# A change to a kernel

A Trainium2 kernel in raw Bass. Each change is traced through the code before it is run; then its result is given, and at the end why.

## The inputs

From the reference program:

~~~python
kernel_name = 'mk_decoder_postln_d1_seqx_r4_3dcf20'
~~~

The reference program's inputs, by name, type and shape:

~~~text
x: float32 [128, 128, 256]
ctx_768: float32 [128, 128, 192]
mask_BxS_bf1: bool [128, 128]
mask_BxS2_bf1: bool [128, 128]
L0_attn_in_proj_w: float32 [1024, 256]
L0_attn_conv_w: float32 [512, 1, 4]
L0_attn_conv_b: float32 [512]
L0_attn_x_proj_w: float32 [96, 512]
L0_attn_dt_proj_w: float32 [512, 64]
L0_attn_dt_proj_b: float32 [512]
L0_attn_A_log: float32 [512, 16]
L0_attn_D: float32 [512]
L0_attn_out_proj_w: float32 [256, 512]
L0_xattn_Wq: float32 [256, 128]
L0_xattn_Wk: float32 [192, 128]
L0_xattn_Wv: float32 [192, 256]
L0_xattn_W_film_in: float32 [256, 512]
L0_xattn_b_film_in: float32 [512]
L0_xattn_W_film_out: float32 [256, 512]
L0_xattn_b_film_out: float32 [512]
L0_xattn_g_norm_in: float32 [256]
L0_xattn_b_norm_in: float32 [256]
L0_xattn_g_norm_out: float32 [256]
L0_xattn_b_norm_out: float32 [256]
L0_xattn_g_ffn: float32 [256]
L0_xattn_b_ffn: float32 [256]
L0_xattn_W1: float32 [256, 1024]
L0_xattn_b1: float32 [1024]
L0_xattn_W2: float32 [1024, 256]
L0_xattn_b2: float32 [256]
L0_xattn_log_dt: float32 [256]
L0_xattn_A_re: float32 [256, 64]
L0_xattn_A_im: float32 [256, 64]
L0_xattn_C_re: float32 [256, 64]
L0_xattn_C_im: float32 [256, 64]
L0_xattn_D_skip: float32 [256]
L0_xattn_mod_gate: float32 []
L0_ffn_mix_kernel: float32 [3, 256]
L0_ffn_W1: float32 [9, 256, 64]
L0_ffn_b1: float32 [9, 64]
L0_ffn_W2: float32 [9, 64, 256]
L0_ffn_b2: float32 [9, 256]
L0_ffn_Wo1: float32 [256, 64]
L0_ffn_bo1: float32 [64]
L0_ffn_Wo2: float32 [64, 9]
L0_ffn_bo2: float32 [9]
L0_ffn_gamma: float32 [256]
L0_ffn_beta: float32 [256]
~~~

## The kernel

This version passes the check below. Parts that the changes do not touch are left out, as marked.

~~~python
from contextlib import ExitStack
import concourse.bass as bass
from concourse import mybir
ALU = mybir.AluOpType
ACT = mybir.ActivationFunctionType
AX = mybir.AxisListType
F32 = mybir.dt.float32
BF16 = mybir.dt.bfloat16
U8 = mybir.dt.uint8
P = 128
L = 128
D = 256
DH = D // P
DG = 64
DI = 512
C = DI // P
NS = 16
R = 64
G = 4
T = G * L
CTX = 192
CT2 = CTX - P
H = 4
HD = 32
TOPK = 32
KR = TOPK // 8
MOD = 1024
EPS = 1e-5
SM = 64
HID = 1024
NP_ = 9
DM = D // 4
RING = 8
SUM_LAG = 4
POOL_LAG = 4
ACT_AHEAD = 3
PE_AHEAD = 1
PAIRS = 4
BC_AT = 15
Y_AT = 2
GATE_AT = 4
NEG = -3.0e38
OFF = -1.0e30
GD = 8
TOEP = 4
SCAN_COLS = 16896
KEPT = 2
QC = 5
V_CONVW, V_CONVB, V_DTB, V_D, V_ALOG = 0, 16, 20, 24, 28
V_B1, V_MIX, V_FB1, V_BO1, NV = 92, 100, 106, 111, 112
W_GIN, W_BIN, W_GFFN, W_BFFN, W_B2, W_GOUT, W_BOUT, W_GAM, W_BET = range(9)
NW = 9 * D + 1
PER = dict(
# ... lines 54 to 64 left out
FRONT = ["xc0", "xc1", "xc2", "xc3", "z0", "z1", "z2", "z3", "si", "xp", "bt", "dt0", "dt1", "dt2", "dt3",
         "se", "sr", "sl", "ds0", "ds1", "ds2", "ds3", "sp0", "sp1", "sp2", "sp3", "tu0", "tu1", "tu2", "tu3"]
BACK = (["y3", "op0", "op1", "op2", "op3", "ln1", "mask", "rs1", "x1", "ln2", "rs2", "x1T", "qk"]
        + [s + str(b) for b in range(G) for s in ("sc", "tka", "tkb", "tkc", "tkd", "sm", "dg", "at")]
        + ["xa", "film0", "film1", "film2", "film3"])
PE_AT = dict(xc0=2, xc1=3, xc2=6, xc3=7, op0=8, op1=8, op2=9, op3=10, z0=13, z1=13, z2=14, x1T=17, z3=19, qk=21,
# ... lines 71 to 73 left out
ACT_AT = dict(xc0=5, y3=5, xc1=5, xc2=6, xc3=9, z0=12, x1=14, z1=14, z2=15, x1T=16, z3=19, qk=23, si=24, xp=26,
# ... lines 75 to 77 left out
DVE_AT = dict(xc0=4, xc1=4, xc2=5, xc3=6, ln1=12, ln2=18, tka0=24, tkb0=24, tkc0=24, tkd0=26, sm0=26, tka1=31,
              tkb1=32, tkc1=33, tkd1=34, sm1=35, tka2=38, sr=38, tkb2=39, tkc2=40, tkd2=41, sm2=42, tka3=46, tkb3=47,
              tkc3=48, tkd3=49, sm3=49, film0=57, film1=59, film2=62, film3=63)
POOL_AT = dict(mask=4, y3=6, rs1=15, rs2=21, sp0=45, sp1=48, sp2=53, sp3=59)
def steps_at(table, u, which):
    return [s for s, at in table.items() if at == u and s in which]
LAST_READ = dict(
    xc0=("conv", 1), xc1=("conv", 2), xc2=("conv", 3), xc3=("conv", 4),
# ... lines 86 to 93 left out
TILES = dict(op0=["o0"], op1=[], op2=["o1"], op3=[], x1T=["t0", "t1"], qk=["q", "k"], xa=["xa0", "xa1"],
             **{f"sc{b}": [] for b in range(G)}, **{f"at{b}": [f"a{b}"] for b in range(G)},
             **{f"film{b}": [f"f{b}"] for b in range(G)})
ORDER = [t for s in PE_AT for t in TILES.get(s, [s])]
BANK = {t: n % 2 for n, t in enumerate(ORDER)}
def is_front(tile):
    return tile in FRONT
def bank_before(tile, which):
    held = None
    for t in ORDER:
        if t == tile:
            return held
        if BANK[t] == BANK[tile] and is_front(t) in which:
            held = t
    return None
def through_pe(u):
    return u % 2 == 1
def state(u):
    n = u % NS
    return n // 2 + (NS // 2 if through_pe(u) else 0)
def halves_before(u):
    return u // 2
class Carve:
    def __init__(self, arena, start=0):
        self.arena, self.at = arena, start
    def f32(self, cols, rows=P):
        v = self.arena[0:rows, self.at:self.at + cols]
        self.at += cols
        assert self.at <= self.arena.shape[1], self.at
        return v
    def bf16(self, cols, rows=P):
        return self.f32((cols + 1) // 2, rows).bitcast(BF16)
    def u8(self, cols, rows=P):
        return self.f32((cols + 3) // 4, rows).bitcast(U8)
class Shared:
    def __init__(self, nc, arena, B):
        self.x_ld = [nc.alloc_semaphore(f"x_ld{g}") for g in range(D // DG)]
        self.t_ld = [nc.alloc_semaphore(f"toeplitz_ld{k}") for k in range(TOEP)]
        self.w3_ld = nc.alloc_semaphore("p3_w_ld")
# ... lines 133 to 141 left out
        self.w1 = cv.f32(DH * HID).rearrange("p (k e) -> p k e", k=DH)
        self.w2 = cv.f32(8 * D).rearrange("p (m d) -> p m d", m=8)
        self.wo1 = cv.f32(DH * 2 * DM).rearrange("p (k e) -> p k e", k=DH)
        self.wo2 = cv.f32(NP_, DM + 1)
        self.w1c = cv.f32(DH * (NP_ - 1) * DM).rearrange("p (k e) -> p k e", k=DH)
        self.w2c = cv.f32(QC * D).rearrange("p (q d) -> p q d", q=QC)
        self.vec = cv.f32(NV)
        self.wide = cv.f32(9 * D)
class Semaphores:
    def __init__(self, nc):
        self.nc, self.held = nc, []
    def named(self, name):
        self.held.append(self.nc.alloc_semaphore(name))
        return self.held[-1]
    def clear(self):
        self.nc.all_engine_barrier()
        self.nc.clear_and_free_semaphores(self.held)
        self.nc.all_engine_barrier()
        self.held = []
def decoder_layer(nc, i_, out, NB):
    B = NB * G
    x1_d = nc.dram_tensor("x1_scratch", [L, B, D], F32).ap()
    xa_d = nc.dram_tensor("xa_scratch", [CTX, B * L], F32).ap()
    xin_d = nc.dram_tensor("xin_scratch", [D // DG, L, B, DG], F32).ap()
    y_d = nc.dram_tensor("y_scratch", [D // DG, L, B, DG], F32).ap()
    bc_d = nc.dram_tensor("bc_scratch", [2 * NS, B * L], F32).ap()
    kr_d = nc.dram_tensor("kernel_scratch", [D, 2 * L], F32).ap()
    wf_d = nc.dram_tensor("film_scratch", [CTX + 1, MOD], F32).ap()
    with ExitStack() as ctx:
        arena = ctx.enter_context(nc.sbuf_tensor("arena", [P, 53200], F32))
        psum = ctx.enter_context(nc.psum_tensor("psum", [P, 8, 512], F32))
# ... lines 173 to 181 left out
def all_blocks(eng, iteration, NB):
    iteration(0, 0, True, False)
    if NB > 2:
        iteration(1, 1, True, True)
        if NB > 4:
            with eng.Fori(0, (NB - 4) // 2, 1) as q:
                iteration(q * 2 + 2, 0, True, True)
                iteration(q * 2 + 3, 1, True, True)
        iteration(NB - 2, 0, True, True)
    iteration(NB - 1, 1, False, True)
def identity(nc, eng, ident, sem):
    eng.memset(ident, 0.0).then_inc(sem, 1)
    eng.wait_ge(sem, 1)
    eng.affine_select(out=ident, in_=ident, compare_op=ALU.not_equal, fill=1.0, base=0,
                      pattern=[[-1, P]], channel_multiplier=1).then_inc(sem, 1)
def setup(nc, sems, i_, arena, psum, kr_d, wf_d):
    NE, NR, NG = 35, 16, 8
    TWO_PI = 6.283185307179586
    MAGIC = 12582912.0
# ... lines 201 to 203 left out
    PI = 3.1415925
    with ExitStack() as ctx:
        def sem(n):
            return sems.named(n)
# ... lines 208 to 259 left out
        def _(pool):
            pool.memset(zeros, 0.0).then_inc(zero_st, 1)
# ... lines 262 to 307 left out
            def link(ins):
                ins.then_inc(dve_step, 1)
                count[0] += 1
                dve.wait_ge(dve_step, count[0])
            def tt(o, x, y, op):
                link(dve.tensor_tensor(o, x, y, op))
# ... lines 314 to 396 left out
def pass1(nc, sems, i_, arena, psum, x1_d, xa_d, xin_d, wf_d, bc_d, kr_d, sh, NB):
    with ExitStack() as ctx:
        S = {n: sems.named(n) for n in PER}
# ... lines 400 to 439 left out
        BT = [cv.f32(G * 2 * NS).rearrange("p (b n) -> p b n", b=G) for _ in range(2)]
# ... lines 441 to 458 left out
        def uT(par, c):
            return uT5[:, c if c < C - 1 else C - 1 + par]
        def before(i, u, back):
            return (i, u - back) if u >= back else (i - 1, C * NS + u - back)
        def tile_ps(name):
            return side[:, BANK[name]]
        def seqs(v):
            return v.rearrange("p (b t) -> p b t", b=G)
        def need(eng, name, i, k):
            count = i * PER[name] + k
            if not isinstance(count, int) or count > 0:
                eng.wait_ge(S[name], count)
        def need_apart(eng, *what):
            counts = [(name, i * PER[name] + k) for name, i, k in what]
            counts = [(name, n if isinstance(n, int) else eng.to_reg(n)) for name, n in counts]
            eng.wait_ge(w_ld, 16 * N_W)
            for name, count in counts:
                if not isinstance(count, int) or count > 0:
                    eng.wait_ge(S[name], count)
        def which_steps(front, back):
            return (FRONT if front else []) + (BACK if back else [])
        N_W = 10
        block = ctx.enter_context(nc.Block())
        @block.sync
        def _(sp):
# ... lines 484 to 489 left out
            def load_xT(i):
                sp.dma_start(xT, i_["xT"][:, :, bass.ts(i, T)]).then_inc(S["ld_xT"], 16)
            def load_back(i):
                need(sp, "st_x1", i - 1, 16)
                need(sp, "xt_mm", i - 1, 2)
                need(sp, "film_mul", i - 1, G)
                sp.dma_start(x1, i_["x"][:, bass.ts(i, G), :]).then_inc(S["ld_x"], 16)
                need(sp, "xa_mm", i - 1, 2)
                sp.dma_start(ctxn, i_["ctx"][:, bass.ts(i, G), :]).then_inc(S["ld_ctx"], 16)
            def load_ahead(i):
                need_apart(sp, ("maskb", i - 1, 1), ("tmb", i - 1, 1), ("k_mm", i - 1, 1))
                sp.dma_start(tmask8, i_["tmask"][:, bass.ts(i, G)]).then_inc(S["ld_mask"], 16)
                sp.dma_start(mask8, i_["vmask"][0:1, bass.ts(i, T)].to_broadcast([P, T])).then_inc(S["ld_mask"], 16)
                sp.dma_start(ctxT0, i_["ctxT"][0:P, bass.ts(i, T)]).then_inc(S["ld_ctxT"], 16)
                sp.dma_start(ctxT1, i_["ctxT"][P:CTX, bass.ts(i, T)]).then_inc(S["ld_ctxT"], 16)
            def store_x1(i):
                need(sp, "x1", i, 4)
                sp.dma_start(x1_d[:, bass.ts(i, G), :], x1).then_inc(S["st_x1"], 16)
            def store_rest(i):
                need(sp, "xaT0", i, 1)
                sp.dma_start(xa_d[0:P, bass.ts(i, T)], xa0).then_inc(S["st_xa"], 16)
                need(sp, "xaT1", i, 1)
                sp.dma_start(xa_d[P:CTX, bass.ts(i, T)], xa1[0:CT2]).then_inc(S["st_xa"], 16)
            def store_xin(i):
                need(sp, "film", i, G)
                for g in range(D // DG):
                    sp.dma_start(xin_d[g][:, bass.ts(i, G), :], xn[:, :, g * DG:(g + 1) * DG])\
                      .then_inc(S["st_xin"], 16)
            def store_bc(i):
                need(sp, "bc", i, 1)
                sp.dma_start(bc_d[:, bass.ts(i, T)], bc).then_inc(S["st_bc"], 16)
            def load_b(i, k):
                if k == 0:
                    need_apart(sp, ("st_bc", i, 16), ("bx", i - 1, 26))
                else:
                    need(sp, "bx", i - 1, 24 + 2 * k + 2)
                sp.dma_start(Bb[:, 2 * k:2 * k + 2], bc_d[None, 2 * k:2 * k + 2, bass.ts(i, T)]
                             .to_broadcast([P, 2, T])).then_inc(S[f"ld_B{k}"], 16)
            def load_c(i, v):
                j, w = before(i, v * 2, PAIRS * 2)
                need(sp, "hc", j, w + 2)
                sp.dma_start(Cb[:, v % PAIRS], bc_d[None, NS + v % 8:2 * NS:NS // 2, bass.ts(i, T)]
                             .to_broadcast([P, 2, T])).then_inc(S[f"ld_C{v % PAIRS}"], 16)
            def iteration(i, ahead, front, back, older):
                for v in range(C * NS // 2):
                    load_c(i, v)
                    if v == 1 and older:
                        store_rest(i - 2)
                        store_xin(i - 2)
                    if v == 2:
                        if back:
                            load_back(i - 1)
                        load_b(i, 3)
                    if v == 10 and back:
                        store_x1(i - 1)
                    if v == 12 and ahead:
                        need(sp, "in_mm", i + 1, 8)
                        load_xT(i + 2)
                    if v == 16:
                        load_ahead(i)
                    if v == BC_AT and front:
                        store_bc(i + 1)
                    if v in (27, 29, 31) and front:
                        load_b(i + 1, (v - 27) // 2)
            load_xT(0)
# ... lines 555 to 584 left out
        def _(pe):
            def take_bank(name, i, i_other, which):
                prev = bank_before(name, which)
                if prev is not None:
                    j = i if is_front(prev) == is_front(name) else i_other
                    need(pe, LAST_READ[prev][0], j, LAST_READ[prev][1])
                else:
                    f = i if is_front(name) else i_other
                    b = i_other if is_front(name) else i
                    need(pe, "ut", f - 1, C)
                    need(pe, "film", b - 1, G)
            def step(name, i, par, other, which):
                def bank(tile):
                    take_bank(tile, i, other, which)
                    return tile_ps(tile)
                if name[:2] == "xc" or name[0] == "z":
                    c = int(name[-1])
                    e0 = c * P + (DI if name[0] == "z" else 0)
                    ps = bank(name)
# ... lines 604 to 614 left out
                elif name[:2] == "dt":
                    c = int(name[-1])
                    ps = bank(name)
                    if c == 0:
# ... lines 619 to 627 left out
                elif name[:2] == "tu":
                    c = int(name[-1])
                    ps = bank(name)
                    need(pe, "u", i, c + 1)
# ... lines 632 to 634 left out
                elif name[:2] == "ds":
                    c = int(name[-1])
                    ps = bank(name)
                    need(pe, "rest", i, 1)
# ... lines 639 to 643 left out
                elif name[:2] == "op":
                    b = int(name[-1])
                    ps = tile_ps(f"o{b // 2}") if b % 2 else bank(f"o{b // 2}")
                    if b == 0:
# ... lines 648 to 671 left out
                elif name[:2] == "sc":
                    b = int(name[-1])
                    ps = score
                    if b == 0:
# ... lines 676 to 689 left out
                elif name[:2] == "at":
                    b = int(name[-1])
                    ps = bank(f"a{b}")
                    need(pe, "scaled", i, b + 1)
# ... lines 694 to 706 left out
                elif name[:4] == "film":
                    b = int(name[-1])
                    ps = bank(f"f{b}")
                    if b == 0:
# ... lines 711 to 715 left out
            def spread_bx(i, u):
                v = u // 2
                need(pe, "bxt", i, v + 1)
                j, w = before(i, u, 4)
                need(pe, "scan", j, w + 1)
                for b in range(G):
                    mm = pe.transpose(bx_ps[:, v % 2, b * L:(b + 1) * L], bxt[:, v % 2, b * P:(b + 1) * P], ident)
                mm.then_inc(S["bxp"], 1)
            def sum_states(i, par, u):
                if u < 0:
                    i, par, u = i - 1, 1 - par, C * NS + u
                need(pe, "hc", i, u + 1)
                c, n = u // NS, u % NS
                if n == 0:
                    if c == 0:
                        need(pe, "y", i - 1, C)
                    else:
                        need(pe, "y", i, c)
                    pe.matmul(y_ps, diag_d[:, c], xs[par][:, c], start=True, stop=False)
                pe.matmul(y_ps, ident, ring[:, u % RING], start=False, stop=n == NS - 1).then_inc(S["nsum"], 1)
# ... lines 736 to 767 left out
        def _(act):
            def step(name, i, par):
                c = int(name[-1]) if name[-1].isdigit() else 0
                if name[:2] == "xc":
                    need(act, "in_mm", i, c + 1)
# ... lines 773 to 871 left out
            def read_y(i, c):
                need(act, "nsum", i, (c + 1) * NS)
                if c == 0:
                    need(act, "o_mm", i - 1, 2)
                act.copy(yg[:, c], y_ps).then_inc(S["y"], 1)
            def scale_bx(i, par, u):
                c, v = u // NS, u // 2
                need(act, "bt", i, 1)
                need(act, "ut", i, c + 1)
                need(act, "bxp", i, v - 1)
                for b in range(G):
                    a = act.activation(bxt[:, v % 2, b * P:(b + 1) * P], uT(par, c)[:, b * P:(b + 1) * P], ACT.Identity,
                                       scale=BT[par][:, b, state(u):state(u) + 1])
                a.then_inc(S["bxt"], 1)
            def iteration(i, par, front, back):
                names = which_steps(front, back)
                for u in range(C * NS):
# ... lines 889 to 897 left out
                    if through_pe(w):
                        if w < C * NS:
                            scale_bx(i, par, w)
                        elif front:
                            scale_bx(i + 1, 1 - par, w - C * NS)
                    if u > NS and n == Y_AT:
                        read_y(i, c - 1)
                    for s in steps_at(ACT_AT, u, names):
# ... lines 906 to 929 left out
        def _(dve):
            def norm_stats(i, src, st, mvn):
                for b in range(G):
                    dve.bn_stats(stats[:, b], src[:, b]).then_inc(S[st], 1)
                need_apart(dve, (st, i, G))
                for b in range(G):
                    a = dve.bn_aggr(mv[:, b], stats[:, b])
                a.then_inc(S[mvn], 1)
            def step(name, i, par):
                c = int(name[-1]) if name[-1].isdigit() else 0
                if name[:2] == "xc":
                    need(dve, "conv0", i, c + 1)
# ... lines 942 to 1010 left out
            def iteration(i, par, front, back):
                names = which_steps(front, back)
                for u in range(C * NS):
# ... lines 1014 to 1025 left out
                    for st in steps_at(DVE_AT, u, names):
                        if st == "film0" and front:
                            need(dve, "ds_mm", i + 1, C)
                        if st in FRONT:
# ... lines 1030 to 1044 left out
        def _(pool):
            def inverse_deviation(i, mvn, ven, rsn):
                need(pool, mvn, i, 1)
                if rsn == "rs1":
                    need(pool, "film", i - 1, G)
                pool.tensor_tensor(ve, mv[:, :, 1], eps, ALU.add).then_inc(S[ven], 1)
                need(pool, ven, i, 1)
                pool.tensor_tensor(rs, ve, nhalf, ALU.pow).then_inc(S[rsn], 1)
            def gate(i, par, c):
                need(pool, "y", i, c + 1)
                need(pool, "zs", i, 1)
                pool.tensor_tensor(yg[:, c], yg[:, c], zs[par][:, c], ALU.mult).then_inc(S["yg"], 1)
            def step(name, i, par):
                c = int(name[-1]) if name[-1].isdigit() else 0
                if name == "y3":
                    gate(i, par, C - 1)
# ... lines 1061 to 1080 left out
            def times_c(i, u):
                if u < 0:
                    i, u = i - 1, C * NS + u
                need(pool, "scan", i, u + 1)
                need(pool, f"ld_C{u // 2 % PAIRS}", i, 16 * (u // 2 // PAIRS + 1))
                h = ring[:, u % RING]
                pool.tensor_tensor(h, h, Cb[:, u // 2 % PAIRS, u % 2], ALU.mult).then_inc(S["hc"], 1)
            def iteration(i, par, front, back):
                names = which_steps(front, back)
                for u in range(C * NS):
                    c, n = u // NS, u % NS
                    if n == 0:
                        need(pool, "u", i, c + 1)
                    if not through_pe(u):
                        if c == 0:
                            need(pool, f"ld_B{state(u) // 2}", i, 16)
# ... lines 1097 to 1100 left out
                    if u >= POOL_LAG or back:
                        times_c(i, u - POOL_LAG)
                    if u > NS and u % NS == GATE_AT:
                        gate(i, par, u // NS - 1)
                    for s in steps_at(POOL_AT, u, names):
# ... lines 1106 to 1122 left out
def load_toeplitz(eng, kr_d, sh, q, k):
    row = kr_d[(q * TOEP + k) * GD:(q * TOEP + k + 1) * GD, :]
    src = bass.AP(row.tensor, row.offset, [[1, P], [2 * L, GD], [1, L]])
    eng.dma_start(sh.rev[k], src).then_inc(sh.t_ld[k], 16)
def pass2(nc, sems, i_, psum, xin_d, y_d, kr_d, wf_d, sh, B):
    NB_ = TOEP
    ROUND = GD * NB_
    ROUNDS = D // ROUND
    PER_GROUP = DG // ROUND
    with ExitStack() as ctx:
        def sem(n):
            return sems.named(n)
        x_ld, t_ld, x2, rev, tz = sh.x_ld, sh.t_ld, sh.x2, sh.rev, sh.tz
        turned = [sem(f"turned{k}") for k in range(NB_)]
        conv_mm, out_v, out_s, y_st = sem("conv_mm"), sem("out_vector"), sem("out_scalar"), sem("y_stored")
        block = ctx.enter_context(nc.Block())
        def load_x(eng, g):
            if g < 2:
                eng.dma_start(x2[g][:, B - G:B], xin_d[g][:, B - G:B]).then_inc(x_ld[g], 16)
            else:
                for q in range(2):
                    w = B // 2
                    eng.dma_start(x2[g][:, q * w:(q + 1) * w], xin_d[g][:, q * w:(q + 1) * w]).then_inc(x_ld[g], 16)
        def channels(q, first, n):
            d = q % PER_GROUP * ROUND + first
            return x2[q // PER_GROUP][:, :, d:d + n]
        @block.sync
        def _(sp):
            def store_y(g):
                w = B // 2
                for h in range(2):
                    sp.wait_ge(out_v, NB_ * PER_GROUP * (g + 1))
                    sp.wait_ge(out_s, NB_ * PER_GROUP * (g + 1))
                    sp.dma_start(y_d[g][:, h * w:(h + 1) * w], x2[g][:, h * w:(h + 1) * w]).then_inc(y_st, 16)
            for q in range(1, ROUNDS):
                for k in range(NB_):
                    sp.wait_ge(turned[k], q)
                    load_toeplitz(sp, kr_d, sh, q, k)
                if q > PER_GROUP and q % PER_GROUP == 1 and q // PER_GROUP - 1 < KEPT:
                    store_y(q // PER_GROUP - 1)
            for dst, src in (
                (sh.fo0, wf_d[0:P, 2 * D:MOD]), (sh.fo1, wf_d[P:CTX + 1, 2 * D:MOD]), (sh.w1, i_["w1"]),
                (sh.w2, i_["w2"]), (sh.wo1, i_["wo1"]), (sh.wo2, i_["wo2"]), (sh.w1c, i_["w1c"]),
                (sh.w2c, i_["w2c"]), (sh.vec, i_["vec"]),
                (sh.wide, i_["wide"][0:1, 0:9 * D].to_broadcast([P, 9 * D])),
            ):
                sp.dma_start(dst, src).then_inc(sh.w3_ld, 16)
            sp.wait_ge(y_st, 16 * 2 * KEPT)
            sp.wait_ge(out_v, NB_ * ROUNDS)
            sp.wait_ge(out_s, NB_ * ROUNDS)
        @block.tensor
        def _(pe):
            for q in range(ROUNDS):
                if q % PER_GROUP == 0:
                    pe.wait_ge(x_ld[q // PER_GROUP], 16 * 2)
                for k in range(NB_):
                    pe.wait_ge(turned[k], q + 1)
                    for j in range(2):
                        n = 2 * k + j
                        if q:
                            pe.wait_ge(out_s if n % 2 else out_v, (q - 1) * NB_ + n // 2 + 1)
                        for dd in range(4):
                            col = channels(q, 4 * n + dd, 1)
                            pe.matmul(psum[:, n, dd * B:(dd + 1) * B], tz[k][:, j * 4 + dd],
                                      col.rearrange("p b o -> p (b o)"), start=True, stop=True)\
                              .then_inc(conv_mm, 1)
        def turn(eng, copy, k, q):
            eng.wait_ge(t_ld[k], 16 * (q + 1))
            if q:
                eng.wait_ge(conv_mm, (q - 1) * ROUND + (k + 1) * GD)
            copy(tz[k], rev[k][:, :, ::-1]).then_inc(turned[k], 1)
        def read_out(eng, odd, sem_, copy, turns):
            for k in turns:
                turn(eng, copy, k, 0)
            for q in range(ROUNDS):
                for n in range(odd, 2 * NB_, 2):
                    eng.wait_ge(conv_mm, q * ROUND + 4 * (n + 1))
                    copy(channels(q, 4 * n, 4).rearrange("p b d -> p d b"),
                         psum[:, n, 0:4 * B].rearrange("p (d b) -> p d b", d=4)).then_inc(sem_, 1)
                    if q + 1 < ROUNDS and n // 2 in turns:
                        turn(eng, copy, n // 2, q + 1)
        @block.gpsimd
        def _(pool):
            for q in range(ROUNDS):
                turn(pool, pool.tensor_copy, 0, q)
        @block.vector
        def _(dve):
            read_out(dve, 0, out_v, dve.tensor_copy, (1, 3))
        @block.scalar
        def _(act):
            for g in range(D // DG):
                load_x(act, g)
            read_out(act, 1, out_s, act.copy, (2,))
PER3 = dict(
    g_y=64, g_x1=16, g_xa=32, st_out=16,
    fo_mm=4, fo_mul=4, fo_add=4, xt=1, hn0=4, hn1=4, ht_mm=2, hT=2,
    f1_mm=8, gelu=8, f2_mm=2, d_res=2, d_b2=1, xo=4, xo1=4, xo3=1, x2=4,
    x2t_mm=2, mix0=2, mix1=2, mix=2, wo1_mm=1, tanh=1, h_mm=4, hb=4, hb4=1, wo2_mm=1,
    best=1, ties=1, ranks=1, first=1, onehot=1, m_mm=5, hm=5, w2_mm=2, r3=2,
    xf=4, xf1=4, xf3=1, x3=4,
    st_a=4, mv_a=1, ve_a=1, rs_a=1, st_o=4, mv_o=1, ve_o=1, rs_o=1, st_r=4, mv_r=1, ve_r=1, rs_r=1,
    st_f=4, mv_f=1, ve_f=1, rs_f=1, st_z=4, mv_z=1, ve_z=1, rs_z=1,
)
PE_STEPS = [("f1_0", 0), ("f1_1", 0), ("f2_0", 0), ("f2_1", 0), ("x2T", -1), ("film", 1), ("wo1", -1),
            ("h9_0", -1), ("wo2", -1), ("h9_1", -1), ("hT", 1), ("w2", -1)]
ACT_STEPS = [("f1_0", 0), ("f1_1", 0), ("mix", -1), ("tanh", -1), ("h9_0", -1), ("h9_1", -1), ("hT", 1)]
DVE_STEPS = [("stO", -1), ("nO", -1), ("stR", -1), ("nR", -1), ("d1_0", 0), ("mix", -1), ("film", 1),
             ("d1_1", 0), ("stA", 1), ("nA", 1), ("argmax", -1), ("hm", -1), ("r3_0", -1), ("r3_1", -1),
             ("nF", -1), ("stZ", -1), ("nZ", -1)]
POOL_STEPS = [("dO", -1), ("dR", -1), ("xt", 1), ("b2", 0), ("dA", 1), ("dF", -1), ("dZ", -1)]
PART = {("f1", 0): range(0, 4), ("f1", 1): range(4, 8), ("h9", 0): range(0, 2), ("h9", 1): range(2, 4)}
def pass3(nc, sems, arena, psum, x1_d, xa_d, y_d, out, sh, NB):
    with ExitStack() as ctx:
        S = {n: sems.named("p3_" + n) for n in PER3}
        w_ld, consts = sh.w3_ld, sems.named("p3_consts")
        ident_made = sems.named("p3_ident")
        cv = Carve(arena)
        fo0, fo1, w1, w2, wo1, wo2 = sh.fo0, sh.fo1, sh.w1, sh.w2, sh.wo1, sh.wo2
        w1c, w2c, vec, wide = sh.w1c, sh.w2c, sh.vec, sh.wide
        ident = cv.f32(P)
        ident_b = cv.bf16(P)
        rank = cv.f32(NP_)
        nhalf = cv.f32(G)
        def blocks(n=1):
            return [cv.f32(G * D).rearrange("p (b d) -> p b d", b=G) for _ in range(n)]
        y = blocks()[0]
        x1, xt, x2 = blocks(2), blocks(2), blocks(2)
        hn, xo, xf = blocks()[0], blocks()[0], blocks()[0]
        xa0, xa1 = cv.f32(T), cv.f32(T, CT2 + 1)
        hT = cv.f32(DH * T).rearrange("p (k t) -> p k t", k=DH)
        gT = cv.f32(8 * T).rearrange("p (m t) -> p m t", m=8)
        xm = cv.f32(DH * T).rearrange("p (k t) -> p k t", k=DH)
        th = cv.f32(T, DM + 1)
        hb = cv.f32(QC * T).rearrange("p (q t) -> p q t", q=QC)
        hm = cv.f32(QC * T).rearrange("p (q t) -> p q t", q=QC)
        tied = cv.f32(G * NP_).rearrange("p (b n) -> p b n", b=G)
        best, lead = cv.f32(G), cv.f32(G)
        none, ones = cv.bf16(P, 1), cv.bf16(P, 1)
        picked = cv.bf16(G * DM).rearrange("p (b n) -> p b n", b=G)
        onehot = picked[:, :, 0:NP_]
        st = {k: cv.f32(G * 6).rearrange("p (b s) -> p b s", b=G) for k in "aorfz"}
        mv = {k: cv.f32(G * 2).rearrange("p (b s) -> p b s", b=G) for k in "aorfz"}
        ve = {k: cv.f32(G) for k in "aorfz"}
        rs = {k: cv.f32(G) for k in "aorfz"}
        assert cv.at <= sh.work, cv.at
        N_CONST = 9
        N_W = 10
        def need(eng, name, i, k):
            count = i * PER3[name] + k
            if not isinstance(count, int) or count > 0:
                eng.wait_ge(S[name], count)
        def need_apart(eng, *what):
            counts = [(name, i * PER3[name] + k) for name, i, k in what]
            counts = [(name, n if isinstance(n, int) else eng.to_reg(n)) for name, n in counts]
            eng.wait_ge(w_ld, 16 * N_W)
            for name, count in counts:
                if not isinstance(count, int) or count > 0:
                    eng.wait_ge(S[name], count)
        def following(i):
            return i if isinstance(i, int) and i == NB - 1 else i + 1
        def seqs(v):
            return v.rearrange("p (b t) -> p b t", b=G)
        def over_seqs(n):
            return wide[:, n * D:(n + 1) * D][:, None, :].to_broadcast([P, G, D])
        def run(eng, step, order):
            def iteration(i, par, ahead, behind):
                for name, off in order:
                    if (off == 1 and not ahead) or (off == -1 and not behind):
                        continue
                    step(name, i + off, (par + off) % 2)
            for name, off in order:
                if off == 1:
                    step(name, 0, 0)
            all_blocks(eng, iteration, NB)
            for name, off in order:
                if off == -1:
                    step(name, NB - 1, 1)
        block = ctx.enter_context(nc.Block())
        @block.sync
        def _(sp):
            def step(name, i, par):
                if name == "load":
                    need(sp, "xt", i - 1, 1)
                    for g in range(D // DG):
                        src = y_d[g] if g < KEPT else sh.x2[g]
                        sp.dma_start(y[:, :, g * DG:(g + 1) * DG], src[:, bass.ts(i, G), :]).then_inc(S["g_y"], 16)
                    need(sp, "xo3", i - 2, 1)
                    sp.dma_start(x1[par], x1_d[:, bass.ts(i, G), :]).then_inc(S["g_x1"], 16)
                    need(sp, "fo_mm", i - 1, G)
                    sp.dma_start(xa0, xa_d[0:P, bass.ts(i, T)]).then_inc(S["g_xa"], 16)
                    sp.dma_start(xa1[0:CT2], xa_d[P:CTX, bass.ts(i, T)]).then_inc(S["g_xa"], 16)
                elif name == "store":
                    need(sp, "x3", i, G)
                    sp.dma_start(out[:, bass.ts(i, G), :], xf).then_inc(S["st_out"], 16)
            run(sp, step, [("load", 1), ("store", -1)])
            sp.wait_ge(S["st_out"], NB * 16)
        @block.tensor
        def _(pe):
            def step(name, i, par):
                if name == "film":
                    need(pe, "g_xa", i, 32)
                    for b in range(G):
                        if b >= 2:
                            need(pe, "fo_add", i, b - 1)
                        else:
                            need(pe, "hT", i - 1, DH)
                        ps = psum[:, 4 + b % 2]
                        pe.matmul(ps, xa0[:, b * L:(b + 1) * L], fo0, start=True, stop=False)
                        pe.matmul(ps, xa1[0:CT2 + 1, b * L:(b + 1) * L], fo1, start=False, stop=True)\
                          .then_inc(S["fo_mm"], 1)
                elif name == "hT":
                    need(pe, "hn1", i, G)
                    need(pe, "fo_add", i, G)
                    for k in range(DH):
                        for b in range(G):
                            mm = pe.transpose(psum[:, 4 + k, b * L:(b + 1) * L], hn[:, b, k * P:(k + 1) * P], ident)
                        mm.then_inc(S["ht_mm"], 1)
                elif name[:2] == "f1":
                    if name == "f1_0":
                        need(pe, "hT", i, DH)
                        need(pe, "hb", i - 2, 4)
                    for m in PART["f1", int(name[-1])]:
                        if m >= 2:
                            need(pe, "gelu", i, m - 1)
                        for k in range(DH):
                            mm = pe.matmul(psum[:, m % 2], w1[:, k, m * P:(m + 1) * P], hT[:, k],
                                           start=k == 0, stop=k == DH - 1)
                        mm.then_inc(S["f1_mm"], 1)
                elif name[:2] == "f2":
                    o = int(name[-1])
                    need(pe, "r3", i - 2, o + 1)
                    for bb in range(2):
                        b = 2 * o + bb
                        for m in range(8):
                            if b == 0:
                                need(pe, "gelu", i, m + 1)
                            mm = pe.matmul(psum[:, 2 + o, bb * D:(bb + 1) * D], gT[:, m, b * L:(b + 1) * L],
                                           w2[:, m], start=m == 0, stop=m == 7)
                    mm.then_inc(S["f2_mm"], 1)
                elif name == "x2T":
                    need(pe, "x2", i, G)
                    need(pe, "hm", i - 1, QC)
                    for k in range(DH):
                        for b in range(G):
                            mm = pe.transpose(psum[:, 6 + k, b * L:(b + 1) * L], x2[par][:, b, k * P:(k + 1) * P],
                                              ident)
                        mm.then_inc(S["x2t_mm"], 1)
                elif name == "wo1":
                    need(pe, "mix", i, DH)
                    for k in range(DH):
                        mm = pe.matmul(psum[:, 6], wo1[:, k], xm[:, k], start=k == 0, stop=k == DH - 1)
                    mm.then_inc(S["wo1_mm"], 1)
                elif name[:2] == "h9":
                    if name == "h9_0":
                        need(pe, "gelu", following(i), 8)
                    for q in PART["h9", int(name[-1])]:
                        if q >= 2:
                            need(pe, "hb", i, q - 1)
                        for k in range(DH):
                            mm = pe.matmul(psum[:, q % 2], w1c[:, k, q * P:(q + 1) * P], xm[:, k],
                                           start=k == 0, stop=k == DH - 1)
                        mm.then_inc(S["h_mm"], 1)
                elif name == "wo2":
                    need(pe, "tanh", i, 1)
                    for b in range(G):
                        mm = pe.matmul(psum[:, 7, b * NP_:(b + 1) * NP_], th[:, b * L:(b + 1) * L], wo2,
                                       start=True, stop=True)
                    mm.then_inc(S["wo2_mm"], 1)
                elif name == "w2":
                    need(pe, "onehot", i, 1)
                    need(pe, "hb4", i, 1)
                    mask(i, 0)
                    mask(i, 1)
                    need(pe, "d_res", following(i), 2)
                    for o in range(2):
                        pe.matmul(psum[:, 2 + o], none[0:1], ones[0:1][:, None, :].to_broadcast([1, G, P]),
                                  start=True, stop=False)
                    for q in range(QC):
                        need(pe, "hm", i, q + 1)
                        for b in range(G):
                            o = psum[:, 2 + b // 2, b % 2 * D:(b % 2 + 1) * D]
                            mm = pe.matmul(o, hm[:, q, b * L:(b + 1) * L], w2c[:, q], start=False,
                                           stop=q == QC - 1 and b % 2 == 1)
                            if q == QC - 1 and b % 2:
                                mm.then_inc(S["w2_mm"], 1)
                        if q + 2 < QC:
                            mask(i, q + 2)
            def mask(i, q):
                for b in range(G):
                    o = psum[:, 6 + q % 2, b * L:(b + 1) * L]
                    if q < 4:
                        for k in range(2):
                            path = onehot[:, b, 2 * q + k:2 * q + k + 1].to_broadcast([P, DM])
                            mm = pe.matmul(o[k * DM:(k + 1) * DM], path, ident_b, start=True, stop=True)
                    else:
                        pe.matmul(o[0:DM], picked[:, b], ident_b, start=True, stop=True)
                        mm = pe.matmul(o[DM:P], onehot[:, b, 8:9].to_broadcast([P, DM]), ident_b,
                                       start=True, stop=True)
                mm.then_inc(S["m_mm"], 1)
            pe.wait_ge(consts, N_CONST)
            pe.wait_ge(w_ld, 16 * N_W)
            run(pe, step, PE_STEPS)
        @block.scalar
        def _(act):
            def step(name, i, par):
                if name == "hT":
                    need(act, "f1_mm", i - 1, 8)
                    for k in range(DH):
                        need(act, "ht_mm", i, k + 1)
                        act.copy(hT[:, k], psum[:, 4 + k]).then_inc(S["hT"], 1)
                elif name[:2] == "f1":
                    if name == "f1_0":
                        need(act, "f2_mm", i - 1, 2)
                    for m in PART["f1", int(name[-1])]:
                        need(act, "f1_mm", i, m + 1)
                        act.activation(gT[:, m], psum[:, m % 2], ACT.Gelu, bias=vec[:, V_B1 + m:V_B1 + m + 1])\
                            .then_inc(S["gelu"], 1)
                elif name == "mix":
                    need(act, "h_mm", i - 1, 4)
                    for k in range(DH):
                        need(act, "x2t_mm", i, k + 1)
                        act.activation(xm[:, k], psum[:, 6 + k], ACT.Identity,
                                       scale=vec[:, V_MIX + 3 * k + 1:V_MIX + 3 * k + 2]).then_inc(S["mix0"], 1)
                elif name == "tanh":
                    need(act, "wo1_mm", i, 1)
                    need(act, "wo2_mm", i - 1, 1)
                    act.activation(th[0:DM], psum[0:DM, 6], ACT.Tanh, bias=vec[0:DM, V_BO1:V_BO1 + 1])\
                        .then_inc(S["tanh"], 1)
                    need(act, "hm", i - 1, QC)
                    act.activation(hb[DM:P, 4], psum[DM:P, 6], ACT.Identity,
                                   bias=vec[DM:P, V_FB1 + 4:V_FB1 + 5]).then_inc(S["hb4"], 1)
                elif name[:2] == "h9":
                    if name == "h9_0":
                        need(act, "hm", i - 1, QC)
                    for q in PART["h9", int(name[-1])]:
                        need(act, "h_mm", i, q + 1)
                        act.activation(hb[:, q], psum[:, q % 2], ACT.Identity,
                                       bias=vec[:, V_FB1 + q:V_FB1 + q + 1]).then_inc(S["hb"], 1)
            act.wait_ge(w_ld, 16 * N_W)
            act.wait_ge(consts, N_CONST)
            run(act, step, ACT_STEPS)
        @block.vector
        def _(dve):
            def stats(i, src, k):
                need(dve, "ve_" + k, i - 1, 1)
                need(dve, "rs_" + k, i - 1, 1)
                for b in range(G):
                    dve.bn_stats(st[k][:, b], src[:, b]).then_inc(S["st_" + k], 1)
                need_apart(dve, ("st_" + k, i, G))
                for b in range(G):
                    a = dve.bn_aggr(mv[k][:, b], st[k][:, b])
                a.then_inc(S["mv_" + k], 1)
            def normed(i, dst, src, k, sem):
                need(dve, "rs_" + k, i, 1)
                need(dve, "mv_" + k, i, 1)
                for b in range(G):
                    dve.tensor_scalar(dst[:, b], src[:, b], mv[k][:, b, 0:1], rs[k][:, b:b + 1],
                                      ALU.subtract, ALU.mult).then_inc(S[sem], 1)
            def normed_affine(i, dst, src, k, first, second, gain, bias):
                def row(n):
                    return wide[:, n * D:(n + 1) * D]
                need(dve, "rs_" + k, i, 1)
                for b in range(G):
                    dve.scalar_tensor_tensor(out=dst[:, b], in0=src[:, b], scalar=mv[k][:, b, 0:1], in1=row(gain),
                                             op0=ALU.subtract, op1=ALU.mult).then_inc(S[first], 1)
                for b in range(G):
                    need(dve, first, i, b + 1)
                    dve.scalar_tensor_tensor(out=dst[:, b], in0=dst[:, b], scalar=rs[k][:, b:b + 1], in1=row(bias),
                                             op0=ALU.mult, op1=ALU.add).then_inc(S[second], 1)
            def pair(v, o):
                return v[:, 2 * o:2 * o + 2]
            def halves(ps):
                return ps.rearrange("p (b d) -> p b d", b=2)
            def step(name, i, par):
                if name == "film":
                    need(dve, "g_y", i, 64)
                    for b in range(G):
                        ps = psum[:, 4 + b % 2]
                        need(dve, "fo_mm", i, b + 1)
                        dve.tensor_tensor(y[:, b], y[:, b], ps[:, 0:D], ALU.mult).then_inc(S["fo_mul"], 1)
                        need(dve, "fo_mul", i, b + 1)
                        dve.tensor_tensor(y[:, b], y[:, b], ps[:, D:2 * D], ALU.add).then_inc(S["fo_add"], 1)
                elif name == "stA":
                    need(dve, "xt", i, 1)
                    stats(i, xt[par], "a")
                elif name == "nA":
                    need(dve, "ht_mm", i - 1, DH)
                    normed_affine(i, hn, xt[par], "a", "hn0", "hn1", W_GFFN, W_BFFN)
                elif name[:2] == "d1":
                    o = int(name[-1])
                    need(dve, "f2_mm", i, o + 1)
                    dve.tensor_tensor(pair(xt[par], o), halves(psum[:, 2 + o]), pair(xt[par], o), ALU.add)\
                       .then_inc(S["d_res"], 1)
                elif name == "stO":
                    need(dve, "d_b2", i, 1)
                    stats(i, xt[par], "o")
                elif name == "nO":
                    need(dve, "x2", i - 1, G)
                    normed_affine(i, xo, xt[par], "o", "xo", "xo1", W_GOUT, W_BOUT)
                    need(dve, "xo1", i, G)
                    dve.tensor_tensor(xo, xo, x1[par], ALU.add).then_inc(S["xo3"], 1)
                elif name == "stR":
                    need(dve, "xo3", i, 1)
                    stats(i, xo, "r")
                elif name == "nR":
                    normed(i, x2[par], xo, "r", "x2")
                elif name == "mix":
                    for k in range(DH):
                        need(dve, "mix0", i, k + 1)
                        src, dst = seqs(psum[:, 6 + k]), seqs(xm[:, k])
                        w = V_MIX + 3 * k
                        dve.scalar_tensor_tensor(out=dst[:, :, 1:L], in0=src[:, :, 0:L - 1], scalar=vec[:, w:w + 1],
                                                 in1=dst[:, :, 1:L], op0=ALU.mult, op1=ALU.add).then_inc(S["mix1"], 1)
                    for k in range(DH):
                        need(dve, "mix1", i, k + 1)
                        src, dst = seqs(psum[:, 6 + k]), seqs(xm[:, k])
                        w = V_MIX + 3 * k
                        dve.scalar_tensor_tensor(out=dst[:, :, 0:L - 1], in0=src[:, :, 1:L],
                                                 scalar=vec[:, w + 2:w + 3], in1=dst[:, :, 0:L - 1],
                                                 op0=ALU.mult, op1=ALU.add).then_inc(S["mix"], 1)
                elif name == "argmax":
                    ps = psum[:, 7, 0:G * NP_].rearrange("p (b n) -> p b n", b=G)
                    need(dve, "wo2_mm", i, 1)
                    dve.tensor_reduce(best, ps, AX.X, ALU.max).then_inc(S["best"], 1)
                    need(dve, "best", i, 1)
                    dve.tensor_tensor(tied, ps, best[:, :, None].to_broadcast([P, G, NP_]), ALU.is_equal)\
                       .then_inc(S["ties"], 1)
                    need(dve, "ties", i, 1)
                    dve.tensor_tensor(tied, tied, rank[:, None, :].to_broadcast([P, G, NP_]), ALU.mult)\
                       .then_inc(S["ranks"], 1)
                    need(dve, "ranks", i, 1)
                    dve.tensor_reduce(lead, tied, AX.X, ALU.max).then_inc(S["first"], 1)
                    need(dve, "first", i, 1)
                    need(dve, "m_mm", i - 1, QC)
                    dve.tensor_tensor(onehot, tied, lead[:, :, None].to_broadcast([P, G, NP_]), ALU.is_equal)\
                       .then_inc(S["onehot"], 1)
                elif name == "hm":
                    need(dve, "w2_mm", i - 1, 2)
                    for q in range(QC):
                        if q < 4:
                            need(dve, "hb", i, q + 1)
                        else:
                            need(dve, "hb4", i, 1)
                        need(dve, "m_mm", i, q + 1)
                        dve.tensor_tensor(hm[:, q], hb[:, q], psum[:, 6 + q % 2], ALU.mult)\
                           .then_inc(S["hm"], 1)
                elif name[:2] == "r3":
                    o = int(name[-1])
                    if o == 0:
                        need(dve, "st_out", i - 1, 16)
                    need(dve, "w2_mm", i, o + 1)
                    dve.tensor_tensor(pair(xf, o), halves(psum[:, 2 + o]), pair(x2[par], o), ALU.add)\
                       .then_inc(S["r3"], 1)
                    if o == 1:
                        need(dve, "r3", i, 2)
                        stats(i, xf, "f")
                elif name == "nF":
                    normed_affine(i, xf, xf, "f", "xf", "xf1", W_GAM, W_BET)
                    need(dve, "xf1", i, G)
                    dve.tensor_tensor(xf, xf, x2[par], ALU.add).then_inc(S["xf3"], 1)
                elif name == "stZ":
                    need(dve, "xf3", i, 1)
                    stats(i, xf, "z")
                elif name == "nZ":
                    normed(i, xf, xf, "z", "x3")
            dve.memset(xa1[CT2:CT2 + 1], 1.0).then_inc(consts, 1)
            dve.memset(th[DM:DM + 1], 1.0).then_inc(consts, 1)
            dve.memset(hb[0:DM, 4], 1.0).then_inc(consts, 1)
            dve.memset(picked, 0.0).then_inc(consts, 1)
            dve.memset(none, 0.0).then_inc(consts, 1)
            dve.memset(ones, 1.0).then_inc(consts, 1)
            dve.wait_ge(w_ld, 16 * N_W)
            dve.wait_ge(consts, N_CONST)
            run(dve, step, DVE_STEPS)
        @block.gpsimd
        def _(pool):
            def deviation(i, k):
                need_apart(pool, ("mv_" + k, i, 1))
                pool.tensor_scalar(ve[k], mv[k][:, :, 1], EPS, None, ALU.add).then_inc(S["ve_" + k], 1)
                need(pool, "ve_" + k, i, 1)
                pool.tensor_tensor(rs[k], ve[k], nhalf, ALU.pow).then_inc(S["rs_" + k], 1)
            def step(name, i, par):
                if name == "xt":
                    need(pool, "fo_add", i, G)
                    need(pool, "g_x1", i, 16)
                    need(pool, "xo", i - 2, G)
# ... lines 1609 to 1631 left out
_OUT = "out_0_dram"
def lay_out(inputs, B):
# ... lines 1634 to 1636 left out
    def chunks(v, rows=P):
        return np.ascontiguousarray(v.reshape(-1, rows, v.shape[-1]).transpose(1, 0, 2))
    x, c = a["x"][:B], a["ctx_768"][:B]
    conv_w = f["attn_conv_w"].reshape(C, P, 4).transpose(1, 0, 2).reshape(P, 16)
    def cols(v):
        return v.reshape(-1, P).T
# ... lines 1643 to 1662 left out
    r = {
# ... lines 1664 to 1673 left out
        "log_dt": f["xattn_log_dt"][None], "d_skip": f["xattn_D_skip"][None],
        "w1": chunks(f["xattn_W1"]), "w2": chunks(f["xattn_W2"]), "wo1": chunks(wo1),
        "wo2": np.concatenate([f["ffn_Wo2"], f["ffn_bo2"][None]]), "w1c": chunks(w1c[:, 0:512]), "w2c": w2c,
        "vec": vec, "wide": wide,
    }
    return {k: np.ascontiguousarray(v) for k, v in r.items()}
def kernel(**inputs):
# ... lines 1681 to 1683 left out
    B = inputs["x"].shape[0]
    arrays = lay_out(inputs, B)
    nc = bacc.Bacc("TRN2", target_bir_lowering=False, num_devices=1)
    i_ = {k: nc.dram_tensor(f"in_{k}_dram", v.shape, mybir.dt.from_np(v.dtype), kind="ExternalInput").ap()
          for k, v in arrays.items()}
    out = nc.dram_tensor(_OUT, (L, B, D), F32, kind="ExternalOutput").ap()
# ... lines 1690 to 1693 left out
~~~

## The check

Each version is built for the chip and then run in the instruction-level simulator with its race detector on. The run must end, and the outputs must be finite and agree with the reference within bounds. A version can fail by a data race, a semaphore race, a deadlock, NaN or inf, wrong values, a read of memory that it has not written, or a refusal by the build. The simulator fills memory that was never written with NaN and refuses most reads of bytes that still belong to an earlier tile.

## Change 1, to the kernel above

~~~diff
--- before.py
+++ after.py
@@ -1224,13 +1224,15 @@
     st_f=4, mv_f=1, ve_f=1, rs_f=1, st_z=4, mv_z=1, ve_z=1, rs_z=1,
 )
 PE_STEPS = [("f1_0", 0), ("f1_1", 0), ("f2_0", 0), ("f2_1", 0), ("x2T", -1), ("film", 1), ("wo1", -1),
-            ("h9_0", -1), ("wo2", -1), ("h9_1", -1), ("hT", 1), ("w2", -1)]
+            ("h9_0", -1), ("wo2", -1), ("h9_1", -1), ("masks", -1), ("hT", 1), ("w2", -1)]
 ACT_STEPS = [("f1_0", 0), ("f1_1", 0), ("mix", -1), ("tanh", -1), ("h9_0", -1), ("h9_1", -1), ("hT", 1)]
 DVE_STEPS = [("stO", -1), ("nO", -1), ("stR", -1), ("nR", -1), ("d1_0", 0), ("mix", -1), ("film", 1),
-             ("d1_1", 0), ("stA", 1), ("nA", 1), ("argmax", -1), ("hm", -1), ("r3_0", -1), ("r3_1", -1),
+             ("d1_1", 0), ("stA", 1), ("argmax", -1), ("nA", 1), ("hm", -1), ("r3_0", -1), ("r3_1", -1),
              ("nF", -1), ("stZ", -1), ("nZ", -1)]
 POOL_STEPS = [("dO", -1), ("dR", -1), ("xt", 1), ("b2", 0), ("dA", 1), ("dF", -1), ("dZ", -1)]
 PART = {("f1", 0): range(0, 4), ("f1", 1): range(4, 8), ("h9", 0): range(0, 2), ("h9", 1): range(2, 4)}
+def film_bank(b):
+    return 4 + b if b < 2 else b - 2
 def pass3(nc, sems, arena, psum, x1_d, xa_d, y_d, out, sh, NB):
     with ExitStack() as ctx:
         S = {n: sems.named("p3_" + n) for n in PER3}
@@ -1323,10 +1325,10 @@
                     need(pe, "g_xa", i, 32)
                     for b in range(G):
                         if b >= 2:
-                            need(pe, "fo_add", i, b - 1)
+                            need(pe, "gelu", i - 1, 8)
                         else:
                             need(pe, "hT", i - 1, DH)
-                        ps = psum[:, 4 + b % 2]
+                        ps = psum[:, film_bank(b)]
                         pe.matmul(ps, xa0[:, b * L:(b + 1) * L], fo0, start=True, stop=False)
                         pe.matmul(ps, xa1[0:CT2 + 1, b * L:(b + 1) * L], fo1, start=False, stop=True)\
                           .then_inc(S["fo_mm"], 1)
@@ -1376,6 +1378,8 @@
                     if name == "h9_0":
                         need(pe, "gelu", following(i), 8)
                     for q in PART["h9", int(name[-1])]:
+                        if q < 2 and not (isinstance(i, int) and i >= NB - 2):
+                            need(pe, "fo_add", i + 2, q + 3)
                         if q >= 2:
                             need(pe, "hb", i, q - 1)
                         for k in range(DH):
@@ -1388,11 +1392,12 @@
                         mm = pe.matmul(psum[:, 7, b * NP_:(b + 1) * NP_], th[:, b * L:(b + 1) * L], wo2,
                                        start=True, stop=True)
                     mm.then_inc(S["wo2_mm"], 1)
-                elif name == "w2":
+                elif name == "masks":
                     need(pe, "onehot", i, 1)
                     need(pe, "hb4", i, 1)
                     mask(i, 0)
                     mask(i, 1)
+                elif name == "w2":
                     need(pe, "d_res", following(i), 2)
                     for o in range(2):
                         pe.matmul(psum[:, 2 + o], none[0:1], ones[0:1][:, None, :].to_broadcast([1, G, P]),
@@ -1497,7 +1502,7 @@
                 if name == "film":
                     need(dve, "g_y", i, 64)
                     for b in range(G):
-                        ps = psum[:, 4 + b % 2]
+                        ps = psum[:, film_bank(b)]
                         need(dve, "fo_mm", i, b + 1)
                         dve.tensor_tensor(y[:, b], y[:, b], ps[:, 0:D], ALU.mult).then_inc(S["fo_mul"], 1)
                         need(dve, "fo_mul", i, b + 1)
~~~

### Trace

1. The hunks, in order.
   - `PE_STEPS`: a new step `masks` (offset -1) between `h9_1` and `hT`.
   - `DVE_STEPS`: `argmax` (-1) now precedes `nA` (+1).
   - `film_bank(b)`: b=0,1 map to banks 4,5 and b=2,3 to banks 0,1.
   - PE `film`: for b>=2 the wait `fo_add, i, b-1` becomes `gelu, i-1, 8`, and the bank comes from `film_bank`.
   - PE `h9`: for q<2 there is a new wait `fo_add, i+2, q+3`, skipped when i is an int >= NB-2.
   - PE `w2` is split: the waits on `onehot` and `hb4`, plus `mask(i,0)` and `mask(i,1)` (banks 6,7), move to `masks`.
   - DVE `film`: reads `film_bank(b)`.

2. PE order in iteration n: f1(n) in banks 0/1, f2(n) in banks 2/3, x2T(n-1) in 6/7, film(n+1) in 4,5,0,1, wo1(n-1) in 6, h9_0(n-1) in 0,1, wo2(n-1) in 7, h9_1(n-1) in 0,1, masks(n-1) in 6,7, hT(n+1) in 4,5, w2(n-1) in 2,3 plus the later masks in 6,7.

3. Can film(n+1) b=2 overwrite bank 0 while ACT still reads f1(n)? The wait is `need(pe, "gelu", i - 1, 8)` with i=n+1, so the count is 8n+8, all eight Gelu reads of block n. Bank 0 was last read by m=6 and bank 1 by m=7, and both are covered. The older h9(n-2) values were released by `need(pe, "hb", i - 2, 4)` in f1_0(n). For film(0) the count is -8+8=0, so no wait is emitted. Banks 0,1 then hold only pass 2 data; that pass's SP waits `out_v` and `out_s` to NB_*ROUNDS, though the code joining the passes is left out.

4. Who frees banks 0,1 after film? In a middle trip the next PE writer is h9_0(n-1). Its wait is `fo_add, i + 2, q + 3` with i=n-1, so fo_add of block n+1. q=0 waits for 4(n+1)+3, which is b=2 (bank 0); q=1 waits for 4(n+1)+4, which is b=3 (bank 1). Each fo_add follows `need(dve, "fo_mul", i, b + 1)`, so the multiply's read of the same bank has finished too. The offset is right.

5. Do trips without h9_0 leave a hole?
   - Prologue: film(0), hT(0), then iteration 0 starts f1_0(0) in bank 0. PE's hT(0) has `need(pe, "fo_add", i, G)`, count 4, before f1_0.
   - Iteration 0: film(1) waits gelu 8; h9 is absent (behind False). hT(1) waits fo_add 8, and f1_0(1) comes after it on the same queue.
   - Iteration NB-2: film(NB-1) runs and h9_0 has i=NB-3, not >= NB-2, so the wait on block NB-1 is emitted.
   - Iteration NB-1: no film (ahead False), and h9_0 has i=NB-2, so no wait; a wait there would have asked for block NB, which never comes. The epilogue has i=NB-1, likewise skipped.
   - NB=2: iteration(1) has i=0 >= 0, skipped, and no film(2) exists. Inside `Fori` i is symbolic and the wait is always emitted, as it must be.

6. Banks 4,5 for b=0,1: film(n+1) waits `hT, i - 1, DH`, so ACT has copied block n out. hT(n+1) writes 4,5 after fo_add reached 4(n+1)+4. The removed `fo_add b-1` wait protected bank reuse inside one film step; four distinct banks make it unnecessary.

7. Is there a bank conflict in the wider overlap? While DVE reads bank 0 for b=2, PE may be writing bank 1 for b=3 and then bank 6 for wo1. wo1 needs `mix`. In `DVE_STEPS` mix(n-1) comes before film(n+1), and its final count shows that both mix reads are done. ACT in that span has finished gelu(n) and reads 6/7 for mix and then 6 for tanh. No other engine touches 0,1 until h9_0 passes its wait.

8. Could the new h9_0 wait close a cycle? DVE film(n+1) needs g_y(n+1) and fo_mm(n+1), and earlier on DVE d1_0(n) needs f2_mm(n,1) while mix(n-1) needs mix0 from ACT, which needs x2t_mm(n-1). All those PE producers precede h9_0(n-1). SP's load(n+1) needs xt(n), which pool does in the previous iteration. ACT's mix(n-1) needs h_mm(n-2,4), also earlier. No cycle. The `gelu` wait in film is already implied by f2_0(n), which waits gelu(n) up to 8.

9. The moved masks. masks(n-1) waits onehot(n-1), from DVE argmax. Before argmax on DVE stand film(n+1), d1_1(n) and stA(n+1). d1_1 needs f2_mm(n,2), already issued. stA needs xt(n+1) from pool; the printed head of that branch needs fo_add(n+1,4), g_x1(n+1) and xo(n-1,4). g_x1(n+1) needs xo3(n-1) from DVE nO, earlier. Part of the pool's step is left out and unchanged. argmax needs wo2_mm(n-1), which PE issues before masks, and m_mm(n-2,5), from the previous w2. PE's wo2 needs tanh(n-1), which needs wo1_mm. h9_1 needs hb, and those need hm(n-2). So masks can be reached. Had argmax stayed behind nA, nA would still not have needed masks.

10. hT(n+1) now stands behind masks, and nA(n+1) behind argmax. nA waits rs_a(n+1), from mv_a(n+1) raised in stA, and ht_mm(n,2) from the previous iteration. Neither needs hT(n+1) or w2(n-1), and hn1 then lets PE proceed. DVE hm(n-1) follows and needs m_mm 1 and 2 from masks, then 3 onward from w2, whose own `d_res, following(i), 2` is met by d1_1(n). Closed without a loop.

11. Are banks 6,7 safe at the earlier point? mask(0) overwrites bank 6, last read by tanh (partitions 0:DM) and by hb4 (DM:P). The hb4 wait moved along, and tanh's completion was a precondition of wo2 on the same PE. mask(1) overwrites bank 7, read by `best` and `ties`; onehot follows both through the ties, ranks and first waits. Between masks and w2 only hT runs, in banks 4,5. mask(2) is issued after hm count 1, mask(3) after 2, as before.

12. SBUF reuse under the swap. argmax touches best, tied, lead, picked; nA touches hn, xt, mv_a, rs_a. They share nothing. mv_a, written by the last bn_aggr, is read by nA only after rs_a, which pool raised after waiting mv_a. The onehot view is rewritten only after m_mm(n-2) reaches 5, so early masks cannot see a later block's path. tied is read by onehot(n-1), and DVE then waits m_mm(n-1,1), a product of onehot, before the next ties write.

13. Legality: each film matmul still writes 512 fp32 columns, one bank, with `start=True` then `start=False`; the Trainium skill says the first one clears the bits over that bank. f1 and h9 groups in 0,1 are complete around it, so no open group is cleared. `mask` is defined in the same function scope before run is called. `masks` matches no earlier name test.

14. Nothing found is broken. The riskiest new access is film b=2,3 in banks 0,1 before h9_0; `need(pe, "fo_add", i + 2, q + 3)` closes it, with hT's fo_add wait covering iteration 0. Among what stays unseen are the rest of the pool step and the code joining the passes. The forecast is a pass.

Verdict before the run: it passes the check (chance of passing: 93 in 100).

### Result

The version passed the check. It also gave the right result on a Trainium2 chip.

## Why change 1 passed

A near version deadlocked:

~~~text
DeadlockException: Deadlock detected!
simulate(): machine quiescent with 24 timeline(s) still parked — deadlock:
  core 0 I-15792: parked on SemWait { wait: SyncWait { sync_type: semaphore, id: 152, ant_name: Some("p3_x3"), wait_mode: sem_ge_imm, wait_value: Some(4), wait_reg: None }, receive_overhead_ns: 0 }
  core 0 I-16127: parked on SemWait { wait: SyncWait { sync_type: semaphore, id: 137, ant_name: Some("p3_hb"), wait_mode: sem_ge_imm, wait_value: Some(4), wait_reg: None }, receive_overhead_ns: 29 }
[cut]
~~~

From that version to this one:

~~~diff
--- before.py
+++ after.py
@@ -1327,5 +1327,4 @@
                         if b >= 2:
                             need(pe, "gelu", i - 1, 8)
-                            need(pe, "hb", i - 2, 4)
                         else:
                             need(pe, "hT", i - 1, DH)
~~~

The riskiest point is the reuse of banks 0 and 1 by `film(n+1)`, between `f1(n)` and `h9(n-1)`. Three lines keep it sound. `need(pe, "gelu", i - 1, 8)` waits for ACT's last reads of `f1(n)`. `need(pe, "fo_add", i + 2, q + 3)` holds `h9_0(n-1)` until DVE has finished with each bank. The older `h9(n-2)` values were released by `need(pe, "hb", i - 2, 4)` in `f1_0(n)`, earlier on PE.

The near version put that last text inside `film` as well. There i is n+1, so it asks for all four `hb` increments of block n-1. They need `h_mm(n-1)`, and PE issues `h9_0` and `h9_1` of that block after `film(n+1)`. PE thus waits on its own later instructions. `film(1)` asks for 4*(1-2)+4 = 0 and passes; `film(2)` asks for 4. The message shows an instruction parked on `p3_hb` at 4, likely this one. The `p3_x3` wait at 4 fits SP's `store(0)`, a victim downstream.

The deciding rule, from the code: a wait must not need work that the same queue issues later. The passing version has the wait only in `f1_0`, where i-2 names a block already issued.

The trace in hindsight. The forecast was right. Steps 3 and 4 decided it: step 3 found both the `gelu` release and the earlier `hb` release in `f1_0(n)`, and step 4 the `fo_add` count for each bank. Steps 5 and 8 covered the edge blocks and the cycle question. Step 3 left the code joining the passes open, and step 9 part of the pool step; the pass shows no failure from either in the checked run. The trace named no fault.

To carry over. When a PSUM bank gains a user between two pipeline steps, place its release waits by block number: recompute i-2 for a step that runs one block ahead, and check that the awaited work is not issued later on the same queue.
